# A change to a kernel

A Trainium2 kernel in raw Bass. Each change is traced through the code before it is run; then its result is given, and at the end why.

## The inputs

From the reference program:

~~~python
kernel_name = 'mk_xattn_seq_d2_seqx_r2_2a613f'
~~~

The reference program's inputs, by name, type and shape:

~~~text
x: float32 [2, 2048, 512]
ctx_1024: float32 [2, 77, 512]
mask_BxSxS2_ik0: int32 [2, 2048, 77]
L0_xattn_Wq: float32 [512, 512]
L0_xattn_bq: float32 [512]
L0_xattn_Wk: float32 [512, 512]
L0_xattn_bk: float32 [512]
L0_xattn_Wv: float32 [512, 512]
L0_xattn_bv: float32 [512]
L1_xattn_W_qkv: float32 [1536, 512]
L1_xattn_b_qkv: float32 [1536]
L1_xattn_W_o: float32 [512, 512]
L1_xattn_b_o: float32 [512]
L1_xattn_ln_gamma: float32 [512]
L1_xattn_ln_beta: float32 [512]
~~~

## The kernel

This version passes the check below. Parts that the changes do not touch are left out, as marked.

~~~python
from contextlib import ExitStack
import concourse.bass as bass
from concourse import mybir
F32 = mybir.dt.float32
F32R = mybir.dt.float32r
I32 = mybir.dt.int32
ALU = mybir.AluOpType
ACT = mybir.ActivationFunctionType
AX_X = mybir.AxisListType.X
BATCH, SEQ, DIM, KEYS = 2, 2048, 512, 77
HEADS = 16
HEAD_DIM = DIM // HEADS
P = 128
CH = DIM // P
GROUP_HEADS = P // HEAD_DIM
TILES = 4
BLOCK = TILES * P
BLOCKS = BATCH * SEQ // BLOCK
UNITS = BLOCKS * CH
GCOLS = GROUP_HEADS * KEYS
REST = HEAD_DIM
TAIL = KEYS - REST
AROWS = KEYS + TAIL
BROWS = KEYS + REST
QUERY = OUTPUT = 3 * CH + 2
NEG = -1000000000.0
LN_EPS = 1e-05
SCALE = 1.0 / float(HEAD_DIM) ** 0.5
TURN = 2 * CH
OUT_AT = {0: (0, 6), 1: (6, 14, 24), 2: (24, 28, 42), 3: (42, 44, 50, 52, 56)}
OUT_LAST = {0: (0, 4, 11), 1: (11, 14, 26), 2: (26, 28, 42)}
WARM = 8
Q = 32
PARTS = 3
PADDED = PARTS * Q
LEFT = KEYS - (PARTS - 1) * Q
PAIRS = GROUP_HEADS // 2
HALVES = 2
CT = 2 * P
PV = 512 - P
SPREADS = 7
LAST = BLOCKS - 1
def xattn_kernel(nc, xT, x, mask, ctxT, w0k, w0q, w0v, w1q, w1k, w1v, w1o, cols, rows, out):
    with ExitStack() as ctx:
        def sb(name, shape, dt=F32, stack=ctx):
            return stack.enter_context(nc.sbuf_tensor(name, shape, dt))
        def sem(name):
            return ctx.enter_context(nc.semaphore(name))
        with ExitStack() as prep:
            raw1 = sb("raw1", [P, CH, DIM], F32, prep)
            raw3 = sb("raw3", [P, CH, DIM], F32, prep)
            ctxT_sb = sb("ctxT_sb", [P, CH, BATCH * KEYS], F32, prep)
            v1T = sb("v1T", [P, CH, BATCH * KEYS], F32, prep)
            rest = sb("rest", [KEYS, BATCH, DIM], F32R, prep)
            v0T = sb("v0T", [P, CH, BATCH * KEYS], F32, prep)
            v0o = sb("v0o", [KEYS, BATCH, DIM], F32, prep)
            k0T = sb("k0T", [P, CH, BATCH * KEYS], F32, prep)
            raw0 = sb("raw0", [P, CH, DIM], F32, prep)
            bq0_wide = sb("bq0_wide", [P, CH, P], F32, prep)
            bo_sb = sb("bo_sb", [P, DIM], F32, prep)
# ... lines 61 to 86 left out
        x_raw = sb("x_raw", [P, CH, BLOCK])
        last_y = x_raw
        x_h = sb("x_h", [P, 2, CH, BLOCK], F32R)
        x_l = sb("x_l", [P, 2, CH, BLOCK], F32R)
        mask_sb = sb("mask_sb", [P, TILES, KEYS], I32)
        n0 = sb("n0", [P, TILES, KEYS])
        m0 = sb("m0", [P, TILES, KEYS])
        stat0 = sb("stat0", [P, 3, TILES])
        p0_a = sb("p0_a", [AROWS, 2, BLOCK], F32R)
        p0_b = sb("p0_b", [BROWS, 2, BLOCK], F32R)
        q = sb("q", [P, 2, BLOCK])
        mx = sb("mx", [P, 2, GROUP_HEADS, TILES])
        sm = sb("sm", [P, 2, GROUP_HEADS, TILES])
        rc = sb("rc", [P, 2, GROUP_HEADS, TILES])
        bn6 = sb("bn6", [P, TILES, 6])
        mv = sb("mv", [P, TILES, 2])
        ve = sb("ve", [P, TILES])
        rs = sb("rs", [P, TILES])
        nb = sb("nb", [P, TILES])
        last_mv = sb("last_mv", [P, TILES, 2])
        last_ve = sb("last_ve", [P, TILES])
        last_rs = sb("last_rs", [P, TILES])
        ps_qo = ctx.enter_context(nc.psum_tensor("ps_qo", [P, 2, 512], F32))
        ps_hi = ctx.enter_context(nc.psum_tensor("ps_hi", [P, 2, 512], F32))
        ps_mid = ctx.enter_context(nc.psum_tensor("ps_mid", [P, 4, 512], F32))
        ps_q, ps_out = ps_qo[:, 0], ps_qo[:, 1]
        ps_s = [ps_mid[:, 0], ps_mid[:, 1], ps_hi[:, 0], ps_hi[:, 1]]
        ps_ab = ps_mid[:, 2:4]
        bank = [ps_q] + ps_s + [ps_mid[:, 2], ps_mid[:, 3], ps_out]
        last_out = bank[1:5]
        ld_ctx, ld_cols, ld_rows = sem("ld_ctx"), sem("ld_cols"), sem("ld_rows")
        ld_w0k, ld_w0q = [sem(f"ld_w0k{c}") for c in range(CH)], [sem(f"ld_w0q{c}") for c in range(CH)]
        ld_w0v, ld_w1q = sem("ld_w0v"), sem("ld_w1q")
        ld_w1k, ld_w1v, ld_w1o = sem("ld_w1k"), sem("ld_w1v"), sem("ld_w1o")
        ld_xT, ld_mask, ld_bo = sem("ld_xT"), sem("ld_mask"), sem("ld_bo")
        ld_x = [sem(f"ld_x{t}") for t in range(TILES)]
        ld_last = sem("ld_last")
        u_copied, v0_copied = sem("u_copied"), sem("v0_copied")
        u_stacked, v0_stacked, p0_stacked = [sem("u_stacked0"), sem("u_stacked1")], sem("v0_stacked"), sem("p0_stacked")
        v1_spread, pad_zero, half_done = sem("v1_spread"), sem("pad_zero"), sem("half_done")
        stored = [sem(f"stored{t}") for t in range(TILES)]
        mm_k0T, mm_a0, mm_c0, mm_v0T = sem("mm_k0T"), sem("mm_a0"), sem("mm_c0"), sem("mm_v0T")
        mm_v0, mm_u, mm_k1T, mm_v1T, mm_v1 = sem("mm_v0"), sem("mm_u"), sem("mm_k1T"), sem("mm_v1T"), sem("mm_v1")
        k0T_ready, v0T_ready, k1T_ready, v1T_ready = sem("k0T_ready"), sem("v0T_ready"), sem("k1T_ready"), sem("v1T_ready")
        wq_h_ready, wo_h_ready, u_h_ready = sem("wq_h_ready"), sem("wo_h_ready"), sem("u_h_ready")
        bk1_ready = sem("bk1_ready")
        a0_ready, c0_ready, bq0_ready, u_ready, v0o_ready = sem("a0_ready"), sem("c0_ready"), sem("bq0_ready"), sem("u_ready"), sem("v0o_ready")
        v0_h_ready, v0_ready = sem("v0_h_ready"), sem("v0_ready")
        v1_ready, wo_ready = sem("v1_ready"), sem("wo_ready")
        wq_ready, wq_l_ready, warm_ready = sem("wq_ready"), sem("wq_l_ready"), sem("warm_ready")
        ident_zero, ident_ready, const_ready = sem("ident_zero"), sem("ident_ready"), sem("const_ready")
        q_done, s_done, t_done, pv_done, out_done = sem("q_done"), sem("s_done"), sem("t_done"), sem("pv_done"), sem("out_done")
        l0_done, p0t_done = sem("l0_done"), sem("p0t_done")
        q_ready, exp_done, cth_ready = sem("q_ready"), sem("exp_done"), sem("cth_ready")
        xh_ready, exp0_done, p0h_ready, z_done = sem("xh_ready"), sem("exp0_done"), sem("p0h_ready"), sem("z_done")
        max_done, rcp_done = sem("max_done"), sem("rcp_done")
        ctl_ready, y_done, bn_done, nb_done = sem("ctl_ready"), sem("y_done"), sem("bn_done"), sem("nb_done")
        last_gamma_done, last_beta_done = sem("last_gamma_done"), sem("last_beta_done")
        last_mv_done, last_ve_done, last_rs_done = sem("last_mv_done"), sem("last_ve_done"), sem("last_rs_done")
        last_open, last_added = sem("last_open"), sem("last_added")
        mv_done, var_done = sem("mv_done"), sem("var_done")
        neg0_done, kept0_done = sem("neg0_done"), sem("kept0_done")
        add0_done, sel0_done, max0_done, sub0_done = sem("add0_done"), sem("sel0_done"), sem("max0_done"), sem("sub0_done")
        sum0_done, rcp0_done, prob0_done, p0l_ready = sem("sum0_done"), sem("rcp0_done"), sem("prob0_done"), sem("p0l_ready")
        prob_done, xl_ready = sem("prob_done"), sem("xl_ready")
        rs_done, gamma_done, beta_done = sem("rs_done"), sem("gamma_done"), sem("beta_done")
        def units(i, k):
            return TURN * i + k
        def pairs(i, k, a):
            return PAIRS * units(i, k) + a
        def heads(i, k, h):
            return GROUP_HEADS * TURN * i + GROUP_HEADS * k + h
        def blocks(i, b):
            return 2 * i + b
        def wait(eng, semaphore, count):
            if not (type(count) is int and count <= 0):
                eng.wait_ge(semaphore, count)
        def unit_exists(i, k):
            return type(i) is not int or 0 <= k < UNITS
        def is_last(i, b):
            return type(i) is int and b == LAST
        def block_exists(i, b):
            return type(i) is not int or 0 <= b < BLOCKS
        def slot(r, n):
            return (n - r) % PARTS if r < PARTS else n
        def in_two(ap):
            return ap.rearrange("p (u i r) -> p i u r", i=2, r=Q)
        def two_banks(banks):
            return banks[:, :, 0:CT].rearrange("p i (u r) -> p i u r", r=Q)
        def in_four(ap):
            return ap.rearrange("p (t i r) -> p i t r", t=TILES, r=Q)
        def four_banks(banks):
            return banks[:, :, PV:512].rearrange("p i (t r) -> p i t r", r=Q)
        def halved(k):
            return k < CH - 1 or k >= UNITS - 2
        def halved_ahead(k):
            return k if k < CH - 1 else CH - 1 + k - (UNITS - 2)
        def rows_of_context(k, ap):
            return in_two(ap) if halved(k) else in_four(ap)
# ... lines 186 to 189 left out
        def banks_of_p0(b):
            return ps_ab[0:KEYS, :, CT:2 * CT] if b == 1 else ps_ab[0:KEYS, :, 0:CT]
        def part3(a_h, a_l, b_h, b_l):
            return ((a_h, b_h), (a_l, b_h), (a_h, b_l))
        def f32(ap):
            return ap.bitcast(F32)
        def wide(ap, n):
            return ap.unsqueeze(2).to_broadcast([ap.shape[0], ap.shape[1], n])
        block = ctx.enter_context(nc.Block())
        @block.sync
        def _(sp):
# ... lines 201 to 204 left out
                sp.dma_start(raw1[:, c], w0q.rearrange("(c p) e -> c p e", p=P)[c]).then_inc(ld_w0q[c], 16)
            sp.dma_start(x_raw[:].rearrange("p c t -> p (c t)"), xT[0, 0]).then_inc(ld_xT, 16)
            sp.dma_start(mask_sb[:].rearrange("p t k -> p (t k)"), mask[0, 0]).then_inc(ld_mask, 16)
            sp.dma_start(raw3[:], w0v.rearrange("(c p) e -> p c e", p=P)).then_inc(ld_w0v, 16)
            sp.dma_start(raw2[:], w1q.rearrange("(c p) e -> p c e", p=P)).then_inc(ld_w1q, 16)
            sp.wait_ge(mm_k0T, CH)
            sp.dma_start(raw0[:], w1k.rearrange("(c p) e -> p c e", p=P)).then_inc(ld_w1k, 16)
            flat = rows.rearrange("(o n) -> o n", o=1)
            sp.dma_start(bo_sb[:], flat[:, 2 * DIM:3 * DIM].to_broadcast([P, DIM])).then_inc(ld_bo, 16)
            sp.wait_ge(mm_a0, CH)
            sp.dma_start(raw1[:], w1v.rearrange("(c p) e -> p c e", p=P)).then_inc(ld_w1v, 16)
            def next_x(i, b, first, last):
                if not block_exists(i, b + 1):
                    return
                j = i + (b + 1) // 2
                wait(sp, xl_ready, CH * blocks(i, b) + last)
                wait(sp, l0_done, blocks(i, b + 1))
                sp.dma_start(x_raw[:, first:last].rearrange("p c t -> p (c t)"),
                             xT[(b + 1) % 2, j, :, first * BLOCK:last * BLOCK]).then_inc(ld_xT, 16)
            def next_mask(i, b):
                if not block_exists(i, b + 1):
                    return
                j = i + (b + 1) // 2
                wait(sp, sel0_done, blocks(i, b + 1))
                sp.dma_start(mask_sb[:].rearrange("p t k -> p (t k)"), mask[(b + 1) % 2, j]).then_inc(ld_mask, 16)
            def load_rows(i, b, t):
                if not block_exists(i, b) or is_last(i, b):
                    return
                wait(sp, stored[t], 16 * blocks(i, b - 1))
                sp.dma_start(y[:, b % 2, t, :], x[b % 2, TILES * (i + b // 2) + t]).then_inc(ld_x[t], 16)
            def store(i, b, t):
                if not block_exists(i, b):
                    return
                wait(sp, beta_done, TILES * b + t + 1)
                sp.dma_start(out[b % 2, i + b // 2, t], y[:, b % 2, t, :]).then_inc(stored[t], 16)
            def move(to, frm, done):
                sp.dma_start(f32(to), f32(frm)).then_inc(done, 16)
            def stack_weights(a, b, own, done, remaining, count):
                sp.wait_ge(remaining, count)
                move(a[KEYS:AROWS, own], rest[0:TAIL, own], done)
                move(b[KEYS:BROWS, own], rest[TAIL:KEYS, own], done)
            def stack_probs(i, b):
                if not block_exists(i, b):
                    return
                wait(sp, p0h_ready, blocks(i, b) + 1)
                move(p0_a[KEYS:AROWS, b % 2], p0_a[0:TAIL, b % 2], p0_stacked)
                move(p0_b[KEYS:BROWS, b % 2], p0_a[TAIL:KEYS, b % 2], p0_stacked)
            stack_weights(u_a, u_b, slice(0, 1), u_stacked[0], u_ready, 1)
            sp.wait_ge(p0_stacked, 32)
            next_x(0, 0, 0, 2)
            next_x(0, 0, 2, CH)
            next_mask(0, 0)
            sp.dma_start(raw3[:], w1o.rearrange("(c p) e -> p c e", p=P)).then_inc(ld_w1o, 16)
            sp.dma_start(rows_sb[:].rearrange("p a d -> p (a d)"),
                         flat[:, 0:2 * DIM].to_broadcast([P, 2 * DIM])).then_inc(ld_rows, 16)
            stack_weights(v0_a, v0_b, slice(0, BATCH), v0_stacked, v0_ready, BATCH)
            def spread(to, n, frm, count):
                sp.dma_start(v1[to:to + count, :, n], v1[frm:frm + count, :, 0]).then_inc(v1_spread, 16)
            sp.wait_ge(v1_ready, BATCH)
            spread(0, 1, Q, KEYS - Q)
            spread(2 * Q, 1, 0, Q)
# ... lines 266 to 269 left out
            spread(3 * Q, 2, 2 * Q, LEFT)
            def step(i, k):
                g, b = k % CH, k // CH
                if k == 2:
                    next_x(i, b + 1, 0, 2)
                    stack_probs(i, b + 1)
                    stack_weights(u_a, u_b, slice(1, 2), u_stacked[1], u_ready, 2)
                if k == CH:
                    sp.wait_ge(mm_u, BATCH)
                    sp.wait_ge(wq_ready, 2)
                    sp.wait_ge(wq_l_ready, 2)
                if g == 0:
                    wait(sp, s_done, units(i, k))
                    load_rows(i, b - 1, 0)
                    load_rows(i, b - 1, 1)
                if g == 1:
                    store(i, b - 2, 0)
                    store(i, b - 2, 1)
                    load_rows(i, b - 1, 2)
                    load_rows(i, b - 1, 3)
                if g == 2 and b > 0:
                    next_x(i, b + 1, 0, 2)
                if g == 2:
                    store(i, b - 2, 2)
                if g == 3:
                    next_x(i, b + 1, 2, CH)
                if g == 3 and b > 0:
                    stack_probs(i, b + 1)
                if g == 3:
                    next_mask(i, b + 1)
                if g == 3 and b == LAST - 1:
                    sp.wait_ge(xl_ready, CH * BLOCKS)
                    sp.wait_ge(xh_ready, CH * BLOCKS)
                    last_x = x[LAST % 2, TILES * (LAST // 2):TILES * (LAST // 2 + 1)]
                    sp.dma_start(last_y[:], last_x.rearrange("t p d -> p t d")).then_inc(ld_last, 16)
                if g == 3:
                    store(i, b - 2, 3)
            for k in range(UNITS):
                step(0, k)
            def store_last(t):
                sp.wait_ge(last_beta_done, t + 1)
                sp.dma_start(out[LAST % 2, LAST // 2, t], last_y[:, t, :]).then_inc(stored[t], 16)
            store(0, LAST - 1, 0)
            store(0, LAST - 1, 1)
            store(0, LAST - 1, 2)
            store_last(0)
            store(0, LAST - 1, 3)
            store_last(1)
            store_last(2)
            store_last(3)
            for t in range(TILES):
                sp.wait_ge(stored[t], 16 * BLOCKS)
        @block.gpsimd
        def _(pool):
            def x_rest(i, b, c):
                if not block_exists(i, b):
                    return
                wait(pool, xh_ready, CH * blocks(i, b) + c + 1)
                nc.gpsimd.tensor_tensor(x_l[:, b % 2, c], x_raw[:, c], f32(x_h[:, b % 2, c]), ALU.subtract).then_inc(xl_ready, 1)
            nc.gpsimd.memset(ident[:], 0.0).then_inc(ident_zero, 1)
            pool.wait_ge(ident_zero, 1)
            nc.gpsimd.affine_select(out=ident[:], in_=ident[:], compare_op=ALU.not_equal, fill=1.0, base=0,
                                    pattern=[[-1, P]], channel_multiplier=1).then_inc(ident_ready, 1)
            nc.gpsimd.memset(minus_half[:], -0.5).then_inc(const_ready, 1)
            for c in range(CH):
                x_rest(0, 0, c)
            for c in range(2, CH):
                pool.wait_ge(wq_h_ready, c + 1)
                nc.gpsimd.tensor_tensor(wq_l[:, c], raw2[:, c], f32(wq_h[:, c]), ALU.subtract).then_inc(wq_l_ready, 1)
            def wo_rest(c):
                pool.wait_ge(wo_h_ready, c + 1)
                nc.gpsimd.tensor_tensor(wo_l[:, c], raw3[:, c], f32(wo_h[:, c]), ALU.subtract).then_inc(wo_ready, 1)
            def scale_probs(i, k, h):
                if not unit_exists(i, k):
                    return
                wait(pool, rcp_done, heads(i, k, h) + 1)
                ap = prob[:, k % 2, :, h, 0:KEYS]
                nc.gpsimd.tensor_tensor(ap, ap, wide(rc[:, k % 2, h], KEYS), ALU.mult).then_inc(prob_done, 1)
            def root(i, b, h):
                if not block_exists(i, b):
                    return
                own = slice(2 * h, 2 * h + 2)
                wait(pool, var_done, 2 * blocks(i, b) + h + 1)
                nc.gpsimd.tensor_tensor(rs[:, own], ve[:, own], minus_half[:, own], ALU.pow).then_inc(rs_done, 1)
            def gamma(i, b, t):
                if not block_exists(i, b):
                    return
                wait(pool, z_done, TILES * blocks(i, b) + t + 1)
                nc.gpsimd.tensor_tensor(y[:, b % 2, t], y[:, b % 2, t], rows_sb[:, 0], ALU.mult).then_inc(gamma_done, 1)
            def beta(i, b, t):
                if not block_exists(i, b):
                    return
                wait(pool, gamma_done, TILES * blocks(i, b) + t + 1)
                nc.gpsimd.tensor_tensor(y[:, b % 2, t], y[:, b % 2, t], rows_sb[:, 1], ALU.add).then_inc(beta_done, 1)
            def affine(i, b, t):
                gamma(i, b, t)
                beta(i, b, t)
            def last_root(n):
                pool.wait_ge(last_ve_done, n + 1)
                nc.gpsimd.tensor_tensor(last_rs[:, n:n + 1], last_ve[:, n:n + 1], minus_half[:, 0:1], ALU.pow).then_inc(last_rs_done, 1)
            def step(i, k):
                g, b = k % CH, k // CH
                if k == CH:
                    pool.wait_ge(ld_rows, 16)
                if k == UNITS - 1:
                    affine(i, b - 1, 0)
                    affine(i, b - 1, 1)
                for h in range(GROUP_HEADS):
                    scale_probs(i, k, h)
                if k == 0:
                    wo_rest(0)
                    wo_rest(1)
                if k == CH - 1:
                    wo_rest(2)
                    wo_rest(3)
                if g == 0:
                    root(i, b - 2, 1)
                    affine(i, b - 2, 0)
                    affine(i, b - 2, 1)
                if g == 1:
                    x_rest(i, b + 1, 0)
                    x_rest(i, b + 1, 1)
                    affine(i, b - 2, 2)
                if g == 2:
                    root(i, b - 1, 0)
                    x_rest(i, b + 1, 2)
                    x_rest(i, b + 1, 3)
                    affine(i, b - 2, 3)
            def last_step():
                root(0, LAST - 1, 1)
                affine(0, LAST - 1, 2)
                last_root(0)
                gamma(0, LAST - 1, 3)
                last_root(1)
                beta(0, LAST - 1, 3)
                last_root(2)
                last_root(3)
            pool.wait_ge(mm_k1T, 2)
            pool.wait_ge(v0o_ready, BATCH)
            nc.gpsimd.memset(prob[:].rearrange("p a t h k -> p (a t h) k")[:, :, KEYS:PADDED], 0.0).then_inc(pad_zero, 1)
            pool.wait_ge(const_ready, 1)
            for k in range(UNITS):
                step(0, k)
            last_step()
        @block.scalar
        def _(act):
            act.dma_start(cols_sb[:].rearrange("p a c -> p (a c)"), cols).then_inc(ld_cols, 16)
            for c in range(1, CH, 2):
                act.dma_start(raw0[:, c], w0k.rearrange("(c p) e -> c p e", p=P)[c]).then_inc(ld_w0k[c], 16)
            def leave(banks, made, to, bias, ready, scale=1.0, first=0, last=CH):
                for c in range(first, last):
                    act.wait_ge(made, c // 2 + 1)
                    src = banks[c // 2][:, 0:2 * BATCH * KEYS].rearrange("p (e k) -> p e k", e=2)[:, c % 2]
                    nc.scalar.activation(to[:, c], src, ACT.Identity, bias=bias[:, c:c + 1], scale=scale).then_inc(ready, 1)
            def round_first_x():
                act.wait_ge(ld_xT, 16)
                for c in range(CH):
                    nc.scalar.activation(x_h[:, 0, c], x_raw[:, c], ACT.Copy).then_inc(xh_ready, 1)
            def exp0(i, b):
                if not block_exists(i, b):
                    return
                wait(act, sub0_done, blocks(i, b) + 1)
                nc.scalar.activation(m0[:], m0[:], ACT.Exp).then_inc(exp0_done, 1)
            def round_p0(i, b):
                if not block_exists(i, b):
                    return
                wait(act, p0t_done, blocks(i, b) + 1)
                nc.scalar.activation(p0_a[0:KEYS, b % 2].rearrange("p (i n) -> p i n", i=2), banks_of_p0(b), ACT.Copy).then_inc(p0h_ready, 1)
# ... lines 438 to 454 left out
            def round_u(b):
                act.wait_ge(mm_u, b + 1)
                nc.scalar.activation(u_a[0:KEYS, b], ps_out[0:KEYS, :], ACT.Copy).then_inc(u_h_ready, 1)
# ... lines 458 to 462 left out
            round_u(0)
            round_p0(0, 0)
            act.wait_ge(p0h_ready, 1)
            act.dma_start(f32(p0_a[KEYS:AROWS, 0]), f32(p0_a[0:TAIL, 0])).then_inc(p0_stacked, 16)
# ... lines 467 to 470 left out
            def exps(i, k, h):
                if not unit_exists(i, k):
                    return
                wait(act, max_done, heads(i, k, h) + 1)
                wait(act, t_done, pairs(i, k - 2, h // 2) + 1)
                for t in range(TILES):
                    e = nc.scalar.activation(prob[:, k % 2, t, h, 0:KEYS], ps_s[h][:, t * KEYS:(t + 1) * KEYS], ACT.Exp,
                                             bias=mx[:, k % 2, h, t:t + 1], accum_out=sm[:, k % 2, h, t:t + 1])
                e.then_inc(exp_done, 1)
            def round_ct(i, k):
                if not unit_exists(i, k):
                    return
                wait(act, pv_done, units(i, k) + 1)
                nc.scalar.activation(rows_of_context(k, ct_h[:, k // CH % 2, k % CH]), banks_of_context(k), ACT.Copy).then_inc(cth_ready, 1)
            def round_x(i, b, first, last):
                if not block_exists(i, b):
                    return
                wait(act, ld_xT, 32 * blocks(i, b) + 16)
                wait(act, q_done, CH * blocks(i, b - 1))
                for c in range(first, last):
                    nc.scalar.activation(x_h[:, b % 2, c], x_raw[:, c], ACT.Copy).then_inc(xh_ready, 1)
            def normalise(i, b, t):
                if not block_exists(i, b):
                    return
                wait(act, nb_done, 2 * blocks(i, b) + t // 2 + 1)
                nc.scalar.activation(y[:, b % 2, t], y[:, b % 2, t], ACT.Identity, bias=nb[:, t:t + 1],
                                     scale=rs[:, t:t + 1]).then_inc(z_done, 1)
            def first_step(k):
                for h in range(GROUP_HEADS):
                    exps(0, k, h)
                    if k == 2 and h == 2:
                        round_p0(0, 1)
                if k == 2:
                    round_u(1)
                if k == 0:
                    for v in range(BATCH):
                        act.wait_ge(mm_v1, v + 1)
                        nc.scalar.activation(v1[0:KEYS, v, 0], bank[5 + v][0:KEYS, :], ACT.Copy).then_inc(v1_ready, 1)
                round_q(0, k + 1)
                if k == 0:
                    act.wait_ge(ld_w1o, 16)
                    for c in range(CH):
                        nc.scalar.activation(wo_h[:, c], raw3[:, c], ACT.Copy).then_inc(wo_h_ready, 1)
                if k == 1:
                    round_x(0, 1, 0, 2)
                round_ct(0, k - 1)
                if k == 1:
                    exp0(0, 1)
                    round_x(0, 1, 2, CH)
            def step(i, k):
                g, b = k % CH, k // CH
                if g == 3:
                    round_p0(i, b + 1)
                for h in range(GROUP_HEADS):
                    exps(i, k, h)
                if k < UNITS - 1:
                    round_ct(i, k - 1)
                if g == 1:
                    round_x(i, b + 1, 0, 2)
                if g == 2:
                    round_x(i, b + 1, 2, CH)
                round_q(i, k + 1)
                if g == 1:
                    exp0(i, b + 1)
                if g == 0:
                    normalise(i, b - 2, 2)
                    normalise(i, b - 2, 3)
                if g == 2 and b == LAST:
                    normalise(i, b - 1, 0)
                    normalise(i, b - 1, 1)
                if g == 3 and b < LAST:
                    normalise(i, b - 1, 0)
                    normalise(i, b - 1, 1)
            def last_step():
                round_ct(0, UNITS - 2)
                normalise(0, LAST - 1, 2)
                round_ct(0, UNITS - 1)
                normalise(0, LAST - 1, 3)
            for k in range(CH):
                first_step(k)
            for k in range(CH, UNITS):
                step(0, k)
            last_step()
        @block.vector
        def _(dve):
            def layer0_leave(i, b):
# ... lines 557 to 617 left out
            def wq_rest(c):
                dve.wait_ge(wq_h_ready, c + 1)
                nc.vector.tensor_tensor(wq_l[:, c], raw2[:, c], f32(wq_h[:, c]), ALU.subtract).then_inc(wq_ready, 1)
# ... lines 621 to 625 left out
            def u_again(b):
                nc.vector.tensor_copy(u_b[0:KEYS, b], f32(u_a[0:KEYS, b])).then_inc(u_copied, 1)
            def v0_leave(b):
                dve.wait_ge(mm_v0, b + 1)
                nc.vector.tensor_tensor(v0o[:, b], bank[3 + b][0:KEYS, :], bo_sb[0:KEYS], ALU.add).then_inc(v0o_ready, 1)
# ... lines 631 to 651 left out
            def largest(i, k, h):
                if not unit_exists(i, k):
                    return
                wait(dve, s_done, units(i, k) + 1)
                nc.vector.reduce_max(mx[:, k % 2, h], ps_s[h][:, 0:TILES * KEYS].rearrange("p (t k) -> p t k", k=KEYS),
                                     AX_X, negate=True).then_inc(max_done, 1)
            def transposes(i, k, a):
                if not unit_exists(i, k):
                    return
                if k == 0 and a == 0:
                    dve.wait_ge(pad_zero, 1)
                own = slice(2 * a, 2 * a + 2)
# ... lines 664 to 667 left out
            def inverse_sums(i, k, h):
                if not unit_exists(i, k):
                    return
                wait(dve, exp_done, heads(i, k, h) + 1)
                nc.vector.reciprocal(rc[:, k % 2, h], sm[:, k % 2, h]).then_inc(rcp_done, 1)
            def ct_rest(i, k):
                if not unit_exists(i, k):
                    return
                wait(dve, cth_ready, units(i, k) + 1)
                nc.vector.tensor_tensor(rows_of_context(k, ct_l[:, k // CH % 2, k % CH]), banks_of_context(k),
                                        rows_of_context(k, f32(ct_h[:, k // CH % 2, k % CH])), ALU.subtract).then_inc(ctl_ready, 1)
            def residual(i, b, t):
                if not block_exists(i, b):
                    return
                m = TILES * blocks(i, b) + t
                wait(dve, out_done, m + 1)
                wait(dve, ld_x[t], 16 * (blocks(i, b) + 1))
                nc.vector.tensor_tensor(y[:, b % 2, t], ps_out, y[:, b % 2, t], ALU.add).then_inc(y_done, 1)
# ... lines 686 to 712 left out
            def first_step(k):
                for h in range(GROUP_HEADS):
                    largest(0, k, h)
                inverse_sums(0, k, 0)
                if k == 0:
                    inverse_sums(0, k, 1)
                    values_leave(0)
                    values_leave(1)
                    inverse_sums(0, k, 2)
                    transposes(0, k, 0)
                    inverse_sums(0, k, 3)
                    layer0_negative(0, 1)
                    transposes(0, k, 1)
                if k == 1:
                    inverse_sums(0, k, 1)
                    inverse_sums(0, k, 2)
                    layer0_leave(0, 1)
                    layer0_mask(0, 1)
                    inverse_sums(0, k, 3)
                    layer0_select(0, 1)
                    layer0_shift(0, 1)
                    ct_rest(0, k - 1)
                if k == 2:
                    layer0_probs(0, 1)
                    inverse_sums(0, k, 1)
                    transposes(0, k - 1, 0)
                    inverse_sums(0, k, 2)
                    transposes(0, k - 1, 1)
                    p0_rest(0, 1)
                    inverse_sums(0, k, 3)
                    u_rest(1)
                    u_again(1)
                if k == 3:
                    ct_rest(0, k - 2)
                    transposes(0, k - 1, 0)
                    inverse_sums(0, k, 1)
                    transposes(0, k - 1, 1)
                    inverse_sums(0, k, 2)
                    inverse_sums(0, k, 3)
            def step(i, k):
                g, b = k % CH, k // CH
                if g == 0 and b < LAST:
                    residual(i, b - 2, 3)
                if g == 3:
                    residual(i, b - 1, 2)
                for h in range(GROUP_HEADS):
                    largest(i, k, h)
                if g == 0 and b == LAST:
                    residual(i, b - 2, 3)
                inverse_sums(i, k, 0)
                if k == CH:
                    ct_rest(i, k - 2)
                    transposes(i, k - 1, 0)
                transposes(i, k - 1, 1)
                if g == 1:
                    residual(i, b - 1, 0)
                if g == 2:
                    residual(i, b - 1, 1)
                if g == 3:
                    p0_rest(i, b + 1)
                inverse_sums(i, k, 1)
                if g == 0:
                    layer0_negative(i, b + 1)
                    statistics(i, b - 2, 3)
                if g == 1:
                    layer0_select(i, b + 1)
                inverse_sums(i, k, 2)
                if g == 0:
                    layer0_leave(i, b + 1)
                    layer0_mask(i, b + 1)
                if g == 1:
                    layer0_shift(i, b + 1)
                if g == 2:
                    statistics(i, b - 1, 1)
                    variance(i, b - 1, 0)
                if g == 3:
                    statistics(i, b - 1, 2)
                inverse_sums(i, k, 3)
                if g == 0:
                    variance(i, b - 2, 1)
                transposes(i, k, 0)
                ct_rest(i, k - 1)
                if k == UNITS - 2:
                    transposes(i, k, 1)
                if g == 0:
                    offset(i, b - 2, 1)
                if g == 2:
                    offset(i, b - 1, 0)
                if g == 1:
                    statistics(i, b - 1, 0)
                if g == 2:
                    layer0_probs(i, b + 1)
            def last_step():
                k = UNITS - 1
                residual(0, LAST - 1, 2)
                for h in range(GROUP_HEADS):
                    largest(0, k, h)
                inverse_sums(0, k, 0)
                statistics(0, LAST - 1, 2)
                inverse_sums(0, k, 1)
                residual(0, LAST - 1, 3)
                inverse_sums(0, k, 2)
                transposes(0, k, 0)
                inverse_sums(0, k, 3)
                last_residual(0)
                transposes(0, k, 1)
                ct_rest(0, k - 1)
                statistics(0, LAST - 1, 3)
                variance(0, LAST - 1, 1)
                last_residual(1)
                offset(0, LAST - 1, 1)
                last_residual(2)
                last_residual(3)
                ct_rest(0, k)
                for t in range(TILES):
                    last_statistics(t)
                    last_moments(t)
                    last_gamma(t)
                    last_beta(t)
            def last_residual(t):
                dve.wait_ge(last_open, t + 1)
                dve.wait_ge(ld_last, 16)
                nc.vector.tensor_tensor(last_out[t][:], last_out[t][:], last_y[:, t], ALU.add).then_inc(last_added, 1)
            def last_statistics(t):
                dve.wait_ge(out_done, TILES * LAST + t + 1)
                nc.vector.bn_stats(bn6[:, t], last_out[t][:]).then_inc(bn_done, 1)
            def last_moments(t):
                dve.wait_ge(bn_done, TILES * LAST + t + 1)
                nc.vector.bn_aggr(last_mv[:, t], bn6[:, t]).then_inc(last_mv_done, 1)
                dve.wait_ge(last_mv_done, t + 1)
                nc.vector.tensor_scalar(last_ve[:, t:t + 1], last_mv[:, t, 1:2], LN_EPS, None, ALU.add).then_inc(last_ve_done, 1)
            def last_gamma(t):
                nc.vector.scalar_tensor_tensor(out=last_y[:, t], in0=last_out[t], scalar=last_mv[:, t, 0:1],
                                               in1=rows_sb[:, 0], op0=ALU.subtract, op1=ALU.mult).then_inc(last_gamma_done, 1)
            def last_beta(t):
                dve.wait_ge(last_rs_done, t + 1)
                dve.wait_ge(last_gamma_done, t + 1)
                nc.vector.scalar_tensor_tensor(out=last_y[:, t], in0=last_y[:, t], scalar=last_rs[:, t:t + 1],
                                               in1=rows_sb[:, 1], op0=ALU.mult, op1=ALU.add).then_inc(last_beta_done, 1)
            for k in range(CH):
                first_step(k)
            for k in range(CH, UNITS - 1):
                step(0, k)
            last_step()
        @block.tensor
        def _(pe):
            def project(banks, weights, moving, made, loaded, first=0, last=CH):
                for e in range(first, last):
                    if e % 2 == 0:
                        pe.wait_ge(loaded[e // 2], 16)
                    for c in range(CH):
                        mm = nc.tensor.matmul(banks[e // 2][:, (e % 2) * BATCH * KEYS:(e % 2 + 1) * BATCH * KEYS],
# ... lines 865 to 900 left out
            def transpose0(i, b):
                if not block_exists(i, b):
                    return
                wait(pe, prob0_done, blocks(i, b) + 1)
                if b == 1:
                    pe.wait_ge(v1_ready, BATCH)
                    pe.wait_ge(ctl_ready, 1)
                else:
                    wait(pe, ctl_ready, CH * blocks(i, b) - 2)
                for t in range(TILES):
                    mm = nc.tensor.transpose(banks_of_p0(b)[:, t // 2, t % 2 * P:(t % 2 + 1) * P], m0[:, t], ident[:])
                mm.then_inc(p0t_done, 1)
            def query(i, k, first, last):
                if not unit_exists(i, k):
                    return
                b, g = k // CH, k % CH
                own = slice(g * P, (g + 1) * P)
                if first == 0:
                    wait(pe, q_ready, units(i, k))
                if k == CH and first <= 3 * CH < last:
                    pe.wait_ge(u_stacked[1], 32)
                    pe.wait_ge(u_copied, 2)
                for m in range(first, last):
                    if m < 2 * CH:
                        c = m // 2
                        if g == 0 and m % 2 == 0:
                            wait(pe, xh_ready, CH * blocks(i, b) + c + 1)
                        w, v = (wq_h, wq_l)[m % 2][:, c, own], x_h[:, b % 2, c]
                    elif m < 3 * CH:
                        c = m - 2 * CH
                        if g == 0:
                            wait(pe, xl_ready, CH * blocks(i, b) + c + 1)
                        w, v = wq_h[:, c, own], x_l[:, b % 2, c]
                    else:
                        if g == 0 and m == 3 * CH:
                            wait(pe, p0_stacked, 32 * (blocks(i, b) + 1))
                            wait(pe, p0l_ready, blocks(i, b) + 1)
                        w, v = ((u_a[:, b % 2, own], p0_a[:, b % 2]), (u_b[:, b % 2, own], p0_b[:, b % 2]))[m - 3 * CH]
                    mm = nc.tensor.matmul(ps_q, w, v, start=(m == 0), stop=(m == QUERY - 1))
                if last == QUERY:
                    mm.then_inc(q_done, 1)
            def scores(i, k):
# ... lines 943 to 949 left out
                for t in range(TILES):
                    for r in range(0, P, P // 2):
                        for h in range(GROUP_HEADS):
                            rows_of = slice(h * HEAD_DIM, (h + 1) * HEAD_DIM)
                            mm = nc.tensor.matmul(ps_s[h][r:r + P // 2, t * KEYS:(t + 1) * KEYS],
                                                  q[rows_of, k % 2, t * P + r:t * P + r + P // 2],
                                                  k1T[rows_of, g, b % 2 * KEYS:(b % 2 + 1) * KEYS], start=True, stop=True)
                mm.then_inc(s_done, 1)
            def context_tile(i, k, to, r, n):
                b, g = k // CH, k % CH
# ... lines 960 to 966 left out
            def context(i, k):
                if not unit_exists(i, k):
                    return
                b, g = k // CH, k % CH
                wait(pe, t_done, pairs(i, k, PAIRS))
                wait(pe, ctl_ready, units(i, k))
                wait(pe, exp_done, heads(i, k + 1, 2))
                if g == 2 and block_exists(i, b + 1):
                    wait(pe, p0l_ready, blocks(i, b + 1) + 1)
                for n in range(PARTS):
                    for r in range(P // Q):
                        mm = context_tile(i, k, four_banks(ps_mid)[:, r], r, n)
                mm.then_inc(pv_done, 1)
            def context_half(k, half):
                if half == 0:
                    pe.wait_ge(t_done, pairs(0, k, PAIRS))
                    if k == UNITS - 1:
                        pe.wait_ge(y_done, TILES * LAST)
                    else:
                        wait(pe, ctl_ready, units(0, k))
                    if k == 0:
                        pe.wait_ge(v1_spread, 16 * SPREADS)
                    if k == 1:
                        pe.wait_ge(p0l_ready, 2)
                else:
                    pe.wait_ge(half_done, halved_ahead(k) + 1)
                for n in range(PARTS):
                    for side in range(2):
                        to = banks_of_context(k)[:, side].rearrange("p (t j) r -> p j t r", j=HALVES)[:, half]
                        mm = context_tile(0, k, to, 2 * half + side, n)
                mm.then_inc((half_done, pv_done)[half], 1)
            def stacked_values(b, own):
                return (p0_a[:, b % 2, own], v0_a[:, b % 2]), (p0_b[:, b % 2, own], v0_b[:, b % 2])
            def output(i, b, first, last):
                if not block_exists(i, b) or is_last(i, b):
                    return
                for n in range(first, last):
                    t, m = divmod(n, OUTPUT)
                    own = slice(t * P, (t + 1) * P)
                    if m == 0:
                        wait(pe, y_done, TILES * blocks(i, b) + t)
                        if t == 0 and block_exists(i, b + 2):
                            wait(pe, add0_done, blocks(i, b + 2) + 1)
                    if m < 2:
                        w, v = stacked_values(b, own)[m]
                    else:
                        c = (m - 2) // 3
                        if t == 0 and c == CH - 1:
                            wait(pe, ctl_ready, CH * (blocks(i, b) + 1))
                        w, v = part3(ct_h[:, b % 2, c, own], ct_l[:, b % 2, c, own], wo_h[:, c], wo_l[:, c])[(m - 2) % 3]
# ... lines 1017 to 1037 left out
            def last_step():
                k = UNITS - 1
                scores(0, k)
                output(0, LAST - 1, 42, 56)
                context_half(k - 1, 0)
                last_output(0, 0, 2)
                context_half(k - 1, 1)
                last_output(1, 0, 2)
                last_output(2, 0, 2)
                last_output(3, 0, 2)
                last_output(0, 2, 5)
                context_half(k, 0)
                context_half(k, 1)
                last_output(0, 5, 11)
                last_output(0, 11, OUTPUT)
                last_output(1, 2, OUTPUT)
                last_output(2, 2, OUTPUT)
                last_output(3, 2, OUTPUT)
# ... lines 1056 to 1070 left out
            def fold(b, first, last):
                for c in range(first, last):
                    mm = nc.tensor.matmul(ps_out[0:KEYS, :], v0T[:, c, b * KEYS:(b + 1) * KEYS], raw2[:, c],
                                          start=(c == 0), stop=(c == CH - 1))
                if last == CH:
                    mm.then_inc(mm_u, 1)
# ... lines 1077 to 1082 left out
            pe.wait_ge(wq_ready, 2)
            query(0, 0, 0, 4)
            pe.wait_ge(wq_l_ready, 2)
            query(0, 0, 4, 3 * CH)
            for v in range(BATCH):
                to_rows(bank[3 + v], v0T, v, mm_v0)
            project(bank[1:3], raw0, ctxT_sb, mm_k1T, [ld_w1k, ld_w1k], 1, CH)
            pe.wait_ge(u_stacked[0], 32)
            pe.wait_ge(u_copied, 1)
            query(0, 0, 3 * CH, QUERY)
            pe.wait_ge(u_ready, 1)
            project(bank[5:7], raw1, ctxT_sb, mm_v1T, [ld_w1v, ld_w1v], 0, 1)
            pe.wait_ge(k1T_ready, CH)
            pe.wait_ge(v0o_ready, BATCH)
            def first_step(k):
                scores(0, k)
                if k == 0:
                    project(bank[5:7], raw1, ctxT_sb, mm_v1T, [ld_w1v, ld_w1v], 1, CH)
                    query(0, k + 1, 0, 8)
                    pe.wait_ge(v1T_ready, CH)
                    for v in range(BATCH):
                        to_rows(bank[5 + v], v1T, v, mm_v1)
                    query(0, k + 1, 8, QUERY)
                    layer0(0, 1, 0, 2)
                if k == 1:
                    query(0, k + 1, 0, QUERY)
                    layer0(0, 1, 2, TILES)
                if k == 2:
                    pe.wait_ge(add0_done, 2)
                    fold(1, 0, CH)
                    transpose0(0, 1)
                    query(0, k + 1, 0, QUERY)
                if k == 3:
                    query(0, k + 1, 0, QUERY)
                if k > 0:
                    context_half(k - 1, 0)
                    context_half(k - 1, 1)
            def step(i, k):
                g, b = k % CH, k // CH
                at = OUT_LAST if b == LAST else OUT_AT
                def part(n):
                    output(i, b - 1, at[g][n], at[g][n + 1])
                if k == CH:
                    pe.wait_ge(v0_stacked, 32)
                    pe.wait_ge(v0_copied, BATCH)
                scores(i, k)
                if g == 0 and b < LAST:
                    query(i, k + 1, 0, 7)
                    layer0(i, b + 1)
                    query(i, k + 1, 7, 12)
                    context(i, k - 1)
                    query(i, k + 1, 12, QUERY)
                    if k == CH:
                        pe.wait_ge(wo_ready, CH)
                    part(0)
                elif g == 0:
                    query(i, k + 1, 0, 12)
                    part(0)
                    context(i, k - 1)
                    query(i, k + 1, 12, QUERY)
                    part(1)
                elif g == 1:
                    part(0)
                    query(i, k + 1, 0, 10)
                    context(i, k - 1)
                    query(i, k + 1, 10, QUERY)
                    part(1)
                elif g == 2:
                    part(0)
                    query(i, k + 1, 0, 12)
                    context(i, k - 1)
                    query(i, k + 1, 12, QUERY)
                    part(1)
                else:
                    part(0)
                    transpose0(i, b + 1)
                    query(i, k + 1, 0, 5)
                    part(1)
                    query(i, k + 1, 5, 9)
                    context(i, k - 1)
                    query(i, k + 1, 9, 12)
                    part(2)
                    query(i, k + 1, 12, QUERY)
                    part(3)
            for k in range(CH):
                first_step(k)
            for k in range(CH, UNITS - 1):
                step(0, k)
            last_step()
def kernel(**inputs):
    import numpy as np
    import concourse.bacc as bacc
    from concourse.bass_utils import run_bass_kernel_spmd
    def arr(name):
        return np.asarray(inputs[name])
    x, ctx, mask = arr("x"), arr("ctx_1024"), arr("mask_BxSxS2_ik0")
    w_qkv, b_qkv = arr("L1_xattn_W_qkv"), arr("L1_xattn_b_qkv")
    nj = SEQ // BLOCK
    by_channel = [arr("L0_xattn_bq"), arr("L0_xattn_bk"), arr("L0_xattn_bv"), b_qkv[:DIM], b_qkv[DIM:2 * DIM], b_qkv[2 * DIM:]]
    arrays = {
        "xT": x.reshape(BATCH, nj, BLOCK, CH, P).transpose(0, 1, 4, 3, 2).reshape(BATCH, nj, P, CH * BLOCK),
        "x": x,
        "mask": mask.reshape(BATCH, nj, TILES, P, KEYS).transpose(0, 1, 3, 2, 4).reshape(BATCH, nj, P, TILES * KEYS),
        "ctxT": ctx.reshape(BATCH * KEYS, DIM).T,
        "w0k": arr("L0_xattn_Wk").T, "w0q": arr("L0_xattn_Wq"), "w0v": arr("L0_xattn_Wv").T,
        "w1q": w_qkv[:DIM].T, "w1k": w_qkv[DIM:2 * DIM].T, "w1v": w_qkv[2 * DIM:].T, "w1o": arr("L1_xattn_W_o").T,
        "cols": np.stack(by_channel).reshape(6, CH, P).transpose(2, 0, 1).reshape(P, 6 * CH),
        "rows": np.concatenate([arr("L1_xattn_ln_gamma"), arr("L1_xattn_ln_beta"), arr("L1_xattn_b_o")]),
    }
    arrays = {"in_" + n: np.ascontiguousarray(a) for n, a in arrays.items()}
    nc = bacc.Bacc("TRN2", target_bir_lowering=False, num_devices=1)
    aps = {n[3:]: nc.dram_tensor(n, a.shape, mybir.dt.from_np(a.dtype), kind="ExternalInput").ap() for n, a in arrays.items()}
    out = nc.dram_tensor("out_0", (BATCH, SEQ, DIM), F32, kind="ExternalOutput").ap()
    aps["x"] = aps["x"].rearrange("b (n p) d -> b n p d", p=P)
# ... lines 1197 to 1200 left out
~~~

## The check

Each version is built for the chip and then run in the instruction-level simulator with its race detector on. The run must end, and the outputs must be finite and agree with the reference within bounds. A version can fail by a data race, a semaphore race, a deadlock, NaN or inf, wrong values, a read of memory that it has not written, or a refusal by the build. The simulator fills memory that was never written with NaN and refuses most reads of bytes that still belong to an earlier tile. The race detector takes semaphore waits and drains, with what follows from them, as order. Queue order serves between TensorE's matmuls and transposes, except in the row-tile case below; on another engine it does not order a compute instruction's write after an earlier compute instruction's read, whatever the distance. It also counts as data races, when nothing orders them, two engines on one PSUM bank and 32-partition quadrant, reads included; two matmuls from different row tiles of one tiling mode into one bank and quadrant; and two Pool instructions in which different Q7 cores both read or both write the same 16 partitions, the cores being counted from each operand's start partition. A wait on an engine's compute instruction covers its earlier compute instructions. Most reads of SBUF or PSUM bytes last written under another tensor's name are refused, padding included.

## Change 1, to the kernel above

~~~diff
--- before.py
+++ after.py
@@ -27,7 +27,7 @@
 LN_EPS = 1e-05
 SCALE = 1.0 / float(HEAD_DIM) ** 0.5
 TURN = 2 * CH
-OUT_AT = {0: (0, 6), 1: (6, 14, 24), 2: (24, 28, 42), 3: (42, 44, 50, 52, 56)}
+OUT_AT = {0: (0, 6), 1: (6, 14, 24), 2: (24, 28, 42), 3: (42, 50, 52, 56)}
 OUT_LAST = {0: (0, 4, 11), 1: (11, 14, 26), 2: (26, 28, 42)}
 WARM = 8
 Q = 32
@@ -120,7 +120,7 @@
         ld_w1k, ld_w1v, ld_w1o = sem("ld_w1k"), sem("ld_w1v"), sem("ld_w1o")
         ld_xT, ld_mask, ld_bo = sem("ld_xT"), sem("ld_mask"), sem("ld_bo")
         ld_x = [sem(f"ld_x{t}") for t in range(TILES)]
-        ld_last = sem("ld_last")
+        ld_last = [sem(f"ld_last{t}") for t in range(TILES)]
         u_copied, v0_copied = sem("u_copied"), sem("v0_copied")
         u_stacked, v0_stacked, p0_stacked = [sem("u_stacked0"), sem("u_stacked1")], sem("v0_stacked"), sem("p0_stacked")
         v1_spread, pad_zero, half_done = sem("v1_spread"), sem("pad_zero"), sem("half_done")
@@ -232,6 +232,9 @@
                     return
                 wait(sp, stored[t], 16 * blocks(i, b - 1))
                 sp.dma_start(y[:, b % 2, t, :], x[b % 2, TILES * (i + b // 2) + t]).then_inc(ld_x[t], 16)
+            def load_last(k, t):
+                sp.wait_ge(s_done, k + 1)
+                sp.dma_start(last_y[:, t], x[LAST % 2, TILES * (LAST // 2) + t]).then_inc(ld_last[t], 16)
             def store(i, b, t):
                 if not block_exists(i, b):
                     return
@@ -297,11 +300,14 @@
                     stack_probs(i, b + 1)
                 if g == 3:
                     next_mask(i, b + 1)
-                if g == 3 and b == LAST - 1:
+                if g == 1 and b == LAST:
                     sp.wait_ge(xl_ready, CH * BLOCKS)
                     sp.wait_ge(xh_ready, CH * BLOCKS)
-                    last_x = x[LAST % 2, TILES * (LAST // 2):TILES * (LAST // 2 + 1)]
-                    sp.dma_start(last_y[:], last_x.rearrange("t p d -> p t d")).then_inc(ld_last, 16)
+                    load_last(k, 0)
+                    load_last(k, 1)
+                if g == 2 and b == LAST:
+                    load_last(k, 2)
+                    load_last(k, 3)
                 if g == 3:
                     store(i, b - 2, 3)
             for k in range(UNITS):
@@ -313,8 +319,8 @@
             store(0, LAST - 1, 1)
             store(0, LAST - 1, 2)
             store_last(0)
+            store_last(1)
             store(0, LAST - 1, 3)
-            store_last(1)
             store_last(2)
             store_last(3)
             for t in range(TILES):
@@ -373,7 +379,6 @@
                     pool.wait_ge(ld_rows, 16)
                 if k == UNITS - 1:
                     affine(i, b - 1, 0)
-                    affine(i, b - 1, 1)
                 for h in range(GROUP_HEADS):
                     scale_probs(i, k, h)
                 if k == 0:
@@ -390,17 +395,23 @@
                     x_rest(i, b + 1, 0)
                     x_rest(i, b + 1, 1)
                     affine(i, b - 2, 2)
+                if g == 1 and b == LAST:
+                    affine(i, b - 2, 3)
                 if g == 2:
                     root(i, b - 1, 0)
                     x_rest(i, b + 1, 2)
                     x_rest(i, b + 1, 3)
+                if g == 2 and b < LAST:
                     affine(i, b - 2, 3)
             def last_step():
                 root(0, LAST - 1, 1)
+                affine(0, LAST - 1, 1)
                 affine(0, LAST - 1, 2)
                 last_root(0)
+                pool.wait_ge(last_beta_done, 1)
                 gamma(0, LAST - 1, 3)
                 last_root(1)
+                pool.wait_ge(last_beta_done, 2)
                 beta(0, LAST - 1, 3)
                 last_root(2)
                 last_root(3)
@@ -753,12 +764,12 @@
                 g, b = k % CH, k // CH
                 if g == 0 and b < LAST:
                     residual(i, b - 2, 3)
-                if g == 3:
-                    residual(i, b - 1, 2)
                 for h in range(GROUP_HEADS):
                     largest(i, k, h)
                 if g == 0 and b == LAST:
                     residual(i, b - 2, 3)
+                if g == 3:
+                    residual(i, b - 1, 2)
                 inverse_sums(i, k, 0)
                 if k == CH:
                     ct_rest(i, k - 2)
@@ -831,7 +842,7 @@
                     last_beta(t)
             def last_residual(t):
                 dve.wait_ge(last_open, t + 1)
-                dve.wait_ge(ld_last, 16)
+                dve.wait_ge(ld_last[t], 16)
                 nc.vector.tensor_tensor(last_out[t][:], last_out[t][:], last_y[:, t], ALU.add).then_inc(last_added, 1)
             def last_statistics(t):
                 dve.wait_ge(out_done, TILES * LAST + t + 1)
@@ -1110,12 +1121,16 @@
                 if k == 2:
                     pe.wait_ge(add0_done, 2)
                     fold(1, 0, CH)
+                    query(0, k + 1, 0, 4)
                     transpose0(0, 1)
-                    query(0, k + 1, 0, QUERY)
+                    query(0, k + 1, 4, 10)
                 if k == 3:
-                    query(0, k + 1, 0, QUERY)
+                    query(0, k + 1, 0, 10)
                 if k > 0:
                     context_half(k - 1, 0)
+                if k > 1:
+                    query(0, k + 1, 10, QUERY)
+                if k > 0:
                     context_half(k - 1, 1)
             def step(i, k):
                 g, b = k % CH, k // CH
@@ -1154,16 +1169,14 @@
                     query(i, k + 1, 12, QUERY)
                     part(1)
                 else:
+                    transpose0(i, b + 1)
+                    query(i, k + 1, 0, 9)
                     part(0)
-                    transpose0(i, b + 1)
-                    query(i, k + 1, 0, 5)
-                    part(1)
-                    query(i, k + 1, 5, 9)
                     context(i, k - 1)
                     query(i, k + 1, 9, 12)
+                    part(1)
+                    query(i, k + 1, 12, QUERY)
                     part(2)
-                    query(i, k + 1, 12, QUERY)
-                    part(3)
             for k in range(CH):
                 first_step(k)
             for k in range(CH, UNITS - 1):
~~~

### Trace

1. Hunks in order.
   - `OUT_AT[3]` becomes (42, 50, 52, 56): three parts instead of four, tile 3 of `output`.
   - `ld_last` becomes four semaphores.
   - New `load_last(k, t)`: DMA into `last_y[:, t]` (alias of `x_raw`), waits `s_done`.
   - The single load at k=27 becomes four loads at k=29 and k=30.
   - `store_last(1)` precedes `store(0, LAST - 1, 3)`.
   - Pool: `affine(6, 1)` moves to `last_step`, `affine(5, 3)` moves to k=29, and two waits on `last_beta_done` appear.
   - DVE: at g=3 `residual(i, b - 1, 2)` follows `largest`; `last_residual` waits `ld_last[t]`.
   - PE `first_step`: the queries of k=2 and k=3 are split, with 10..QUERY between the two context halves.
   - PE `step`, g=3: `transpose0(i, b + 1)` and `query(0..9)` precede `part(0)`.

2. Semaphores and loads. BLOCKS=8, UNITS=32, LAST=7. Three more semaphores on roughly 110 to 120 stay below the 256 on the core, of which some are reserved. Each `ld_last[t]` gets one DMA of 16 and one wait of 16. Does a load overwrite `x_raw` while block 7 is read? The waits `xl_ready >= 32` and `xh_ready >= 32` cover the Pool and ACT readers. `layer0(7)` is issued at k=24, and `s_done >= 30` covers earlier TensorE work. Shapes: DIM=BLOCK=512, so `last_y[:, t]` is [128, 512]. This closes.

3. Can SP hang on `s_done >= 30` or 31? The scores of k=29 and k=30 need nothing SP issues later on the printed lines: `load_rows(6, ...)` is issued before the k=29 load, and `store(5, 2)` feeds only `stored[2]`. The wait section of `scores` is left out; its semaphores were met before without the moved loads. The DVE consumer of the loads is `last_residual`, after `largest(0, 31, h)`. No cycle is found.

4. Pool tail. `root(6,1)` comes first, then `affine(6,1)` (z_done 26, from ACT at k=30), `affine(6,2)`, `last_root(0)`, and the wait for `last_beta_done >= 1`. DVE's `last_beta(0)` needs `last_rs_done` 1, already issued by Pool, and `last_gamma_done` 1. Then `gamma(6,3)`, `last_root(1)`, and the wait for 2, which `last_beta(1)` supplies after `last_rs_done` 2. `beta(6,3)` then reaches beta_done 28, for which SP's `store(0, 6, 3)` waits; no engine waits for that store before the end. Tiles still count `beta_done` in order 0, 1, 2, 3. `affine(5,3)` at k=29 waits z_done 24, which ACT's k=28 gives. This closes.

5. DVE at g=3. PE `part(0)` starts n=42, m=0, with `wait(pe, y_done, TILES * blocks(i, b) + t)`, so it needs `residual(b-1, 2)`. DVE now runs `largest(k)` first, which waits `s_done` k+1. `scores(i, k)` is issued before `part(0)`, so both sides progress.

6. PE `first_step`, k=2: query(3, 0..4) waits q_ready 3, given by `round_q(0, 2)` in ACT's k=1. Next come `transpose0(0, 1)`, query(3, 4..10) and `context_half(1, 0)` (t_done 4, ctl_ready 1, p0l_ready 2). Could `p0l_ready` 2 need q_done 4? ACT runs `round_p0(0, 1)` inside the exps loop, before `round_q(0, 3)`, and DVE's `p0_rest(0, 1)` follows the transposes of unit 1. It does not. query(3, 10..14) then writes only `ps_q`, and `half_done >= 2` still guards the second half. At k=3, query(4, 0..10) skips the `u_stacked[1]` wait since 12 is not below 10, and query(4, 10..14) meets `10 <= 12 < 14` and takes it. ACT waits q_done 5 before pv_done 3, the same order in which PE issues them. This closes.

7. PE `step`, g=3, PSUM. `transpose0(b+1)` at k=4b+3 waits ctl_ready k-1, so `ct_rest(k-2)` is finished before `ps_ab[:, :, 0:256]` is written. `prob0_done` b+2 comes from DVE at g=2. Query goes to `ps_q`, output to `ps_out`; neither group shares a bank with the other. The bank side closes.

8. Same hunk, SBUF. What does `transpose0` release? `mm.then_inc(p0t_done, 1)`; ACT's `round_p0(i, b + 1)` waits `wait(act, p0t_done, blocks(i, b) + 1)` and nothing else, then writes `p0_a[0:KEYS, b % 2]` for its own b. Who else touches that buffer? `stacked_values(b, own)` reads `p0_a[:, b % 2, own]` and `p0_b[:, b % 2, own]` as stationary operands for m=0 and m=1 of each output tile.
   Trip k=7 (b=1, g=3): `transpose0(0, 2)` raises `p0t_done` to 3, and ACT writes `p0_a[0:77, 0, 0:512]`. `output(0, 0, 42, 50)` computes tile 3 of block 0; n=42 and n=43 are m=0 and m=1, reading `p0_a[:, 0, 384:512]` and `p0_b[:, 0, 384:512]`. Same parity, same bytes.

9. Is another order present? Before the change, `part(0)` was n=42..43, exactly these two reads, issued before `transpose0`, so `p0t_done` covered them. Now both follow the transposes and nine query matmuls. Before them PE waits `q_ready`, `xh_ready`, `xl_ready` and `y_done` 3. None is raised by `round_p0(0, 2)` or waited on by it, and nothing holds ACT until n=43 has read. ACT runs `round_p0` at the very start of its k=7 step, ahead of `exps`, so it waits only for `p0t_done` 3.

10. Further writers. Once `p0h_ready` is 3, SP's `stack_probs(0, 2)` moves data into `p0_a[KEYS:AROWS, 0]` and `p0_b[KEYS:BROWS, 0]`, and DVE's `p0_rest` (partly left out) follows; the SP DMAs also have no wait on output tile 3. The pattern repeats at k=11, 15, 19, 23 and 27 with alternating parity. At k=3 `first_step` runs instead, so k=7 is the first place. At k=31 there is no block 8.

11. Consequence of schedule: ACT may overwrite block 0's probabilities with block 2's before tile 3 reads them. That would also give wrong values, but only depending on timing. The unordered write and read exist on every schedule, since no wait chain joins them.

12. Weighing: the loads, the Pool tail, the DVE move and the split queries close. The reordered g=3 branch leaves ACT's write of `p0_a[0:KEYS, 0]` unordered with TensorE's reads for n=42 (and the DMA writes likewise with n=42 and n=43). The forecast is a data race in SBUF, first met at k=7, with wrong values a possible second effect.

Verdict before the run: it fails with a data race (chance of passing: 3 in 100).

### Result

The version failed with a data race.

~~~text
RaceCondition: Single-core race (core 0)
READ(p0_a) without proper synchronization with prior op WRITE(p0_a) which is Activation instruction #174, but this READ is only synchronized with Activation instructions through #173.
Prior Instruction I-1068 : ACT Activation wait:S[p0t_done]>=3 out=[dt.float32r@p0_a_set:[[1024, 77], [1, 512]]] in=[dt.float32@ps_mid_set+1024:[[2048, 77], [512, 2], [1, 256]], 0, 1, 0] func=ActivationFunctionType.Copy  update:S[p0h_ready]++1
Current Instruction I-4330 :  PE Matmult wait:S[y_done]>=3 out=[dt.float32@ps_qo_set+512:[[1024, 128], [1, 512]]] in=[dt.float32r@v0_a_set:[[1024, 122], [1, 512]], dt.float32r@p0_a_set+384:[[1024, 122], [1, 128]]] start_tensor_calc=True stop_tensor_calc=False tile_size=(128, 128) tile_position=(0, 0) 
~~~

## Trying a fix

Steps 8 and 9 found this fault. I-1068 is ACT's `round_p0(0, 2)`, released by `p0t_done` 3; I-4330 is TensorE's n=42 read of `p0_a` at column 384, whose `y_done` 3 does not order it. Tile 3's m=0 and m=1 must precede the transposes.

~~~diff
--- before.py
+++ after.py
@@ -28,5 +28,5 @@
 SCALE = 1.0 / float(HEAD_DIM) ** 0.5
 TURN = 2 * CH
-OUT_AT = {0: (0, 6), 1: (6, 14, 24), 2: (24, 28, 42), 3: (42, 50, 52, 56)}
+OUT_AT = {0: (0, 6), 1: (6, 14, 24), 2: (24, 28, 42), 3: (42, 44, 50, 52, 56)}
 OUT_LAST = {0: (0, 4, 11), 1: (11, 14, 26), 2: (26, 28, 42)}
 WARM = 8
@@ -1170,12 +1170,13 @@
                     part(1)
                 else:
+                    part(0)
                     transpose0(i, b + 1)
                     query(i, k + 1, 0, 9)
-                    part(0)
+                    part(1)
                     context(i, k - 1)
                     query(i, k + 1, 9, 12)
-                    part(1)
+                    part(2)
                     query(i, k + 1, 12, QUERY)
-                    part(2)
+                    part(3)
             for k in range(CH):
                 first_step(k)
~~~

`p0t_done` again covers n=42 and n=43 before ACT, SP and DVE replace that parity, at k=7 and every later g=3 step. The transposes now wait for `residual(b - 1, 2)` after `largest`, but `scores(k)` precedes both and that residual precedes the first `inverse_sums`, so no cycle appears. The merged nine query matmuls stay. The moved loads, Pool tail and split queries remain the risk of a hidden second fault, a small one by steps 2 to 6. Chance of passing: 88 in 100.

The patched version passed the check.

The run confirms that the order restored at k=7 to 27 cures the fault. It does not test that order alone or run the patched version on a chip. The try's "must precede the transposes" is stricter than the rule: the two matmuls need only come before the last transpose, which carries the increment, or the writers could wait for them by another semaphore. The forecast's inclusion of DVE rests on left-out lines of `p0_rest`. Given up are the three-part split and the early place of the transposes and of the nine query matmuls, ahead of n=42 and n=43: they again stand behind those two, and so behind the wait for `residual(b - 1, 2)`. No other printed place needs mending.

## Why change 1 failed

The deciding rule is the check's: semaphore waits give order, and a wait on an engine's compute instruction covers its earlier compute instructions. In the first kernel `part(0)` was n=42 and n=43 alone, ahead of `transpose0`, so ACT's wait on the last transpose covered both reads.

A chip could be harmed too: the Trainium skill's architecture page says that engines run in parallel and that unsynchronised access to the same memory is a real hazard. Tile 3 could use the wrong block's probabilities (not run).

The trace in hindsight. The forecast of a data race first met at k=7 was right. Steps 8 and 9 decided it and hold: the first follows the transposes' increment to ACT's write, and the second finds what had protected tile 3's reads.

Steps 3 and 6 rest partly on left-out lines of `scores` and `round_q`, and step 10 on `p0_rest`. The failing run stopped at the first race and did not settle them. The patched version keeps the moved loads, the Pool tail, the DVE move and the split queries, and it passed with them together.

The further conflict of step 10, the SP moves into rows KEYS and up of slot 0 against n=42 and n=43, is ordered in the patched version through `p0t_done` and `p0h_ready`.

To carry over. When TensorE work is reordered around an instruction whose semaphore lets another engine overwrite a buffer, list every matmul still to read the old bytes and check that each stays ahead of the increment, or that the writer waits for it in another way.
